# State-space layer with causal convolution, gated norm and mixture-of-experts FFN

A Trainium2 kernel in raw Bass, and a series of changes to it. Each change is traced through the code, then its result is given.

The kernel runs eight tiles of 512 tokens, and each engine executes its own `Fori` loop over them. TensorE writes PSUM through two accumulator banks, a ring of three `a_bank` slots drained by ScalarE and a ring of three `d_bank` slots drained by VectorE; ScalarE does the activations, Pool the convolution history, the `cm` zeroing and the scaled and spread state operands, and the sync engine the DMAs. Many SBUF buffers, such as `hin`, `cm`, `crep` and `xres`, are views that `carve` cuts from one tensor, `arena`, so different phases of a tile reuse the same bytes. Ordering between engines comes from semaphores, many of them wrapped in `Signal`, which turns a tile number and an item name into the count to wait for. Chained vector instructions are mostly ordered by `link`, which waits for the completion of the instruction it wraps.

## The inputs

The reference program's inputs, by name, type and shape:

~~~text
L0_attn_hidden_states: float32 [4, 1024, 256]
L0_attn_W_in: float32 [256, 4640]
L0_attn_b_in: float32 [4640]
L0_attn_conv_w: float32 [2560, 4]
L0_attn_conv_b: float32 [2560]
L0_attn_A_log: float32 [32]
L0_attn_D_param: float32 [32]
L0_attn_dt_bias: float32 [32]
L0_attn_norm_w: float32 [2048]
L0_attn_W_out: float32 [2048, 256]
L0_attn_b_out: float32 [256]
L0_attn_mup_vector: float32 [4640]
L0_ffn_W_router: float32 [8, 256]
L0_ffn_W_sgate: float32 [1, 256]
L0_ffn_Ws_gate_up: float32 [256, 1408]
L0_ffn_Ws_down: float32 [704, 256]
L0_ffn_We_gate_up: float32 [8, 256, 352]
L0_ffn_We_down: float32 [8, 176, 256]
~~~

## The kernel

This version passes the check below. Parts that the changes do not touch are left out, as marked.

~~~python
from contextlib import ExitStack
import concourse.bass as bass
from concourse import mybir
ALU = mybir.AluOpType
ACT = mybir.ActivationFunctionType
AX = mybir.AxisListType
F32 = mybir.dt.float32
F16 = mybir.dt.float16
BF16 = mybir.dt.bfloat16
U32 = mybir.dt.uint32
ABSMAX = bass.bass_isa.ReduceOp.absmax
P = 128
D = 256
KC = D // P
TT = 512
Q = TT // P
H, HP, G, S = 32, 64, 8, 32
DS = H * HP
NX = DS // P
NB = G * S // P
NCONV = NX + 2 * NB
TAPS = 4
E = 8
I_SH, I_MOE = 704, 176
FI = I_SH + E * I_MOE
NF = -(-FI // P)
TAIL = I_MOE % 32
PARTS = [E] * (I_SH // 32) + [e for e in range(E) for _ in range(I_MOE // 32)] + [E + 1 + i for i in range(E * TAIL // 32)]
EPS = 1e-5
DECAY_FLOOR = -104.0
A_LOG_TOP = 80.0
UP = 256.0
RA = RD = 3
CONV_ORDER = [NX, NX + 1, NX + 2, NX + 3] + list(range(NX))
FFN_LAG = 3
TILES = 8
V_LINKS = 103
class Signal:
    def __init__(self, sem, names, first=()):
        self.sem, self.n, self.n0 = sem, len(names), len(first)
        self.pos = {name: i for i, name in enumerate(names)}
        self.first = {name: i for i, name in enumerate(first)}
        assert len(self.pos) == len(names)
    def at(self, t, name):
        if t is None:
            return self.first[name] + 1
        return self.n0 + t * self.n + self.pos[name] + 1
    def before(self, t, name, k):
        i = self.pos[name]
        return self.n0 + t * self.n + max(0, i - k + 1)
# ... lines 51 to 66 left out
def ring_d():
    out = ["comb", "cum", "suffix"]
    for n in range(NF):
        out += [("up", n), ("bc", n)]
    out += [("xt", 0, r) for r in range(4)] + [("bt", 0), ("st", 0)]
    for s in range(Q * G):
        q, g = divmod(s, G)
        out.append(("y", s))
        if q + 1 < Q:
            out += {2: [("xt", q + 1, 0)], 4: [("xt", q + 1, 1)], 5: [("bt", q + 1)], 6: [("xt", q + 1, 2)],
                    7: [("xt", q + 1, 3), ("st", q + 1)]}.get(g, [])
    return out + ["xn0", "xn1", "gt", "small", "rt"] + [("rb", g) for g in range(G)] + ["ot0", "ot1"]
def layer_program(nc, x, w_in, w_small, w_gu, w_out, w_down, par, rows, constf, constb, out):
    ctx = ExitStack()
    with ctx:
        def sb(name, shape, dt):
            return ctx.enter_context(nc.sbuf_tensor(name, shape, dt))
        def sem(name):
            return ctx.enter_context(nc.semaphore(name))
# ... lines 86 to 93 left out
        NIN = 2 * NX + 2 * NB
# ... lines 95 to 100 left out
        mup, b_in, conv_w, conv_b, d_par, norm_w, b_out = views
        row = sb("row", [P, 4, H], F32)
        cf = sb("cf", [P, constf.shape[1]], F32)
        ident, tri_u, tri_s = cf[:, 0:P], cf[:, P:2 * P], cf[:, 2 * P:3 * P]
        onehot = cf[:, 3 * P:3 * P + G * G].rearrange("p (g k) -> p g k", g=G)
        lower = cf[:, 3 * P + G * G:3 * P + G * G + E * E].rearrange("p (a b) -> p a b", b=E)
        cb = sb("cb", [P, constb.shape[1]], BF16)
        identb, maskneg = cb[:, 0:P], cb[:, P:2 * P]
        sel, negsel = cb[:, 2 * P:2 * P + H], cb[:, 2 * P + H:2 * P + 2 * H]
        seltail = cb[:, 2 * P + 2 * H:3 * P + 2 * H]
        ev_scale = sb("ev_scale", [P, NIN], F32)
        ev_bias = sb("ev_bias", [P, NIN], F32)
        carrier = sb("carrier", [P, 1], F32)
        one = sb("one", [P, 1], F32)
        amax = sb("amax", [P, 3], F32)
        gmax = sb("gmax", [P, 3], F32)
        pow2 = sb("pow2", [P, 3], F32)
        up_s = sb("up_s", [P, 3], F32)
        down_s = sb("down_s", [P, 3], F32)
        neg_a = sb("neg_a", [P, H], F32)
        half = sb("half", [P, Q], F32)
        halfg = sb("halfg", [P, Q * G], F32)
        keep_v = sb("keep_v", [P, 1], F32)
        keep_p = sb("keep_p", [P, 1], F32)
        xbc = sb("xbc", [P, NCONV, TT], F32)
        xh = sb("xh", [P, KC, TT], F16)
        xl = sb("xl", [P, KC, TT], F16)
        out_t = sb("out_t", [P, KC, TT], F32)
# ... lines 129 to 152 left out
        ARENA = G * 4 * HP + 8192
# ... lines 154 to 156 left out
        def carve(n):
            at[0] += n
            assert at[0] <= ARENA
            return arena[:, at[0] - n:at[0]]
        UW = TT + TAPS - 1
# ... lines 162 to 189 left out
        bank = [ctx.enter_context(nc.psum_tensor(f"bank{i}", [P, TT], F32)) for i in range(8)]
        acc_bank, a_bank, d_bank = bank[0:2], bank[2:5], bank[5:8]
        RAW, RDW = ring_a(), ring_d()
        PREP = ["xn0", "xn1", "small"]
# ... lines 194 to 205 left out
        d_full = Signal(sem("d_full"), RDW, PREP)
        d_done = Signal(sem("d_done"), RDW, PREP)
        s_chain = sem("s_chain")
        s_u = Signal(sem("s_u"), [("pad", n) for n in range(NCONV)])
        s_hist = Signal(sem("s_hist"), [("hist", n) for n in range(NCONV)])
        s_conv = Signal(sem("s_conv"), list(range(NCONV)))
        s_silu = Signal(sem("s_silu"), list(range(NCONV)))
        s_cmb = Signal(sem("s_cmb"), ["cmb", "da", "cmbb", "cumb"])
        s_down = Signal(sem("s_down"), list(range(NF)))
        s_ffn = sem("s_ffn")
        s_wend = sem("s_wend")
        s_crep = [sem(f"s_crep{b}") for b in range(2)]
        s_cmz = sem("s_cmz")
        s_cm = [sem(f"s_cm{b}") for b in range(2)]
        s_cs = Signal(sem("s_cs"), [(q, b) for q in range(Q) for b in range(2)])
        s_g = Signal(sem("s_g"), [(q, b) for q in range(Q) for b in range(2)])
        s_m = Signal(sem("s_m"), list(range(Q * G)))
        s_carry = sem("s_carry")
        s_sbd = Signal(sem("s_sbd"), [(q, b) for q in range(Q) for b in range(2)])
        s_y = Signal(sem("s_y"), list(range(NX)))
        s_sq = Signal(sem("s_sq"), list(range(NX)))
        s_gs = Signal(sem("s_gs"), list(range(NX)))
        s_gv = sem("s_gv")
        s_x = sem("s_x")
# ... lines 230 to 237 left out
        s_rp = sem("s_rp")
        s_yn = Signal(sem("s_yn"), list(range(0, NX, 2)))
        s_yh = Signal(sem("s_yh"), list(range(NX)))
        s_yl = Signal(sem("s_yl"), list(range(NX)))
        s_wo = Signal(sem("s_wo"), list(range(NX)))
        s_out_t = sem("s_out_t")
        s_out = sem("s_out")
        block = ctx.enter_context(nc.Block())
        def rows_of(n):
            return P if n < NF - 1 else FI - (NF - 1) * P
        def span(q):
            return slice(q * P, (q + 1) * P)
        def carry_vector():
            nc.vector.tensor_copy(carrier[:, :], keep_v[:, :])
        @block.sync
        def _(sp):
            sp.dma_start(parm[:, :], par).then_inc(s_const, 16)
            sp.dma_start(row[:, :, :], rows).then_inc(s_const, 16)
            n_in = raw_in.shape[1] // 4
            for i in range(4):
                sp.dma_start(raw_in[:, i * n_in:(i + 1) * n_in], w_in[:, i * n_in:(i + 1) * n_in]).then_inc(s_raw[0], 16)
            n_gu = raw_gu.shape[1] // 4
            for i in range(4):
                sp.dma_start(raw_gu[:, i * n_gu:(i + 1) * n_gu], w_gu[:, i * n_gu:(i + 1) * n_gu]).then_inc(s_raw[1], 16)
            sp.dma_start(cf[:, :], constf).then_inc(s_const, 16)
            sp.dma_start(cb[:, :], constb.bitcast(BF16)).then_inc(s_const, 16)
            sp.dma_start(wsm[:, :, :], w_small).then_inc(s_const, 16)
            sp.dma_start(wd[:, :, :], w_down).then_inc(s_const, 16)
            sp.wait_ge(s_lo, 4)
            sp.wait_ge(s_hi, 4)
            sp.dma_start(raw_out, w_out).then_inc(s_raw[2], 16)
            sp.wait_ge(s_lo, 8)
            sp.wait_ge(s_hi, 8)
            sp.dma_start(xld, x[0]).then_inc(s_x, 16)
            with sp.Fori(0, TILES) as t:
                sp.wait_ge(s_ffn, t + 1)
                sp.wait_ge(s_cmz, t + 1)
                sp.wait_ge(s_silu.sem, s_silu.at(t, NCONV - 1))
                for q in range(Q):
                    for b in range(2):
                        if q:
                            sp.wait_ge(s_g.sem, s_g.at(t, (q - 1, b)))
                        for r in range(4):
                            k = slice(S * r, S * (r + 1))
                            sp.dma_start(cm[k, 4 * b + r, :], xbc[k, NX + NB + b, span(q)]).then_inc(s_cm[b], 16)
                        if q:
                            sp.wait_ge(d_full.sem, d_full.at(t, ("y", G * (q - 1) + 4 * b + 3)))
                        for h in range(4):
                            for r in range(4):
                                sp.dma_start(crep[S * h:S * (h + 1), 4 * b + r, :],
                                             xbc[S * r:S * (r + 1), NX + NB + b, span(q)]).then_inc(s_crep[b], 16)
                sp.wait_ge(d_done.sem, d_done.at(t, ("y", Q * G - 1)))
                sp.dma_start(xld, x[t + 1]).then_inc(s_x, 16)
                sp.wait_ge(s_out, 16 * t)
                sp.dma_start(xres, x[t]).then_inc(s_xres, 16)
                sp.wait_ge(d_done.sem, d_done.at(t, "ot1"))
                sp.dma_start(out[t], xres).then_inc(s_out, 16)
            sp.wait_ge(s_out, 16 * TILES)
        @block.tensor
        def _(pe):
            mm = nc.tensor.matmul
            def a_slot(t, item):
                pe.wait_ge(a_done.sem, a_done.before(t, item, RA))
                return a_bank[a_done.pos[item] % RA]
            def d_slot(t, item):
                if t is None:
                    return d_bank[d_done.first[item]]
                pe.wait_ge(d_done.sem, d_done.before(t, item, RD))
                return d_bank[d_done.pos[item] % RD]
            def pairs(o, wh, wl, rh, rl, start=True, stop=True):
                mm(o, wh, rh, start=start, stop=False)
                mm(o, wh, rl, start=False, stop=False)
                return mm(o, wl, rh, start=False, stop=stop)
            def project(o, wh, wl):
                for c in range(KC):
                    last = pairs(o, wh[c], wl[c], xh[:, c, :], xl[:, c, :], start=c == 0, stop=c == KC - 1)
                return last
            def in_block(t, item, k):
                cols = slice(k * P, (k + 1) * P)
                b = a_slot(t, item)
                project(b[:, :], [win_h[:, c, cols] for c in range(KC)],
                        [win_l[:, c, cols] for c in range(KC)]).then_inc(a_full.sem, 1)
# ... lines 320 to 339 left out
            def ffn_down(t, n):
                m = rows_of(n)
                pe.wait_ge(d_done.sem, d_done.at(t, ("bc", n)))
                if n == 0:
                    pe.wait_ge(s_out_t, t)
                for c in range(KC):
                    last = mm(acc_bank[c][:, :], wd[0:m, n, c * P:(c + 1) * P], hin[n % 3][0:m, :],
                              start=n == 0, stop=n == NF - 1)
                last.then_inc(s_down.sem, 1)
            def prep_tokens(t, k):
                pe.wait_ge(s_xn, k + 1)
                for c in range(KC):
                    b = d_slot(t, f"xn{c}")
                    for q in range(Q):
                        last = nc.tensor.transpose(b[:, span(q)], xld[:, q, c * P:(c + 1) * P], ident)
                    last.then_inc(d_full.sem, 1)
            def prep_small(t):
                pe.wait_ge(d_done.sem, d_done.at(t, "xn1"))
                b = d_slot(t, "small")
                w = H + E + 1
                for q in range(Q):
                    for c in range(KC):
                        last = mm(b[:, q * w:(q + 1) * w], x32[:, c, span(q)], wsm[:, c, :],
                                  start=c == 0, stop=c == KC - 1)
                last.then_inc(d_full.sem, 1)
            def decay_and_cb(t, q, b):
                eo = a_slot(t, ("E", q, b))
                if q == 0:
                    pe.wait_ge(s_ffn, t + 1)
                    pe.wait_ge(s_cmb.sem, s_cmb.at(t, "cumb"))
                else:
                    pe.wait_ge(s_m.sem, s_m.at(t, G * (q - 1) + 4 * b + 3))
                for r in range(4):
                    g = 4 * b + r
                    for h in range(4):
                        e = mm(eo[S * h:S * (h + 1), span(r)], sel[0:96, 4 * g + h:4 * g + h + 1].broadcast_to([96, S]),
                               cumb[:, span(q)], start=True, stop=True, skip_group_check=True)
                e.then_inc(a_full.sem, 1)
                pe.wait_ge(s_cm[b], 4 * 16 * (t * Q + q + 1))
                for r in range(4):
                    c = mm(acc_bank[b][:, span(r)], xbc[:, NX + b, span(q)], cm[:, 4 * b + r, :], start=True, stop=True)
                c.then_inc(s_g.sem, 1)
            def diff(t, s):
                q, g = divmod(s, G)
                b = a_slot(t, ("diff", s))
                mm(b[:, :], cumb[:, span(q)], negsel[0:96, 4 * g:4 * g + 4].unsqueeze(2).broadcast_to([96, 4, P]),
                   start=True, stop=False)
                for h in range(4):
                    mm(b[:, span(h)], sel[0:96, 4 * g + h:4 * g + h + 1].broadcast_to([96, P]),
                              cumb[:, span(q)], start=False, stop=False, skip_group_check=True)
                mm(b[:, :], identb, maskneg.unsqueeze(1).broadcast_to([P, 4, P]), start=False,
                   stop=True).then_inc(a_full.sem, 1)
            def x_tokens(t, q, r):
                b = d_slot(t, ("xt", q, r))
                for k in range(4):
                    last = nc.tensor.transpose(b[:, span(k)], xbc[:, 4 * r + k, span(q)], ident)
                last.then_inc(d_full.sem, 1)
            def b_tokens(t, q):
                b = d_slot(t, ("bt", q))
                for k in range(NB):
                    last = nc.tensor.transpose(b[:, span(k)], xbc[:, NX + k, span(q)], ident)
                last.then_inc(d_full.sem, 1)
            def states(t, q):
                b = d_slot(t, ("st", q))
                pe.wait_ge(d_done.sem, d_done.at(t, ("xt", q, 3)))
                pe.wait_ge(d_done.sem, d_done.at(t, ("bt", q)))
                for g in range(G):
                    for h in range(4):
                        last = mm(b[S * h:S * (h + 1), g * HP:(g + 1) * HP], bp[:, g, h, :],
                                  xd[:, (4 * g + h) * HP:(4 * g + h + 1) * HP], start=True, stop=True,
                                  skip_group_check=True)
                last.then_inc(d_full.sem, 1)
            def mix(t, s):
# ... lines 413 to 415 left out
                if g % 4 == 0:
                    pe.wait_ge(s_cs.sem, s_cs.at(t, (q, g // 4)))
                    if q:
                        pe.wait_ge(s_sbd.sem, s_sbd.at(t, (q - 1, g // 4)))
                    else:
                        pe.wait_ge(s_sbd.sem, t * s_sbd.n)
                for pr in range(2):
                    for e in range(2):
# ... lines 424 to 432 left out
            with pe.Fori(0, TILES) as t:
                pe.wait_ge(s_xh.sem, s_xh.n0 + t * s_xh.n)
                pe.wait_ge(s_xl.sem, s_xl.n0 + t * s_xl.n)
                for n in range(NCONV):
                    in_block(t, ("u", n), NX + CONV_ORDER[n])
                    if n == 1:
# ... lines 439 to 448 left out
                        b = d_slot(t, "suffix")
                        mm(b[:, 0:Q * H], tri_s, da[:, :, :], start=True, stop=True).then_inc(d_full.sem, 1)
                    if n >= FFN_LAG:
                        ffn_block(t, n - FFN_LAG)
                    if n > FFN_LAG:
                        ffn_down(t, n - FFN_LAG - 1)
                ffn_down(t, NF - 1)
                pe.wait_ge(s_silu.sem, s_silu.at(t, NCONV - 1))
                for r in range(4):
                    x_tokens(t, 0, r)
# ... lines 459 to 479 left out
                def square_sum(n):
                    pe.wait_ge(s_sq.sem, s_sq.at(t, n))
                    mm(acc_bank[1][0:G, :], onehot[:, n // 2, :], sq[n % 2], start=n == 0,
                       stop=n == NX - 1).then_inc(s_gs.sem, 1)
                for n in range(NX):
                    in_block(t, ("z", n), n)
                    if n >= 2:
                        square_sum(n - 2)
                square_sum(NX - 2)
                square_sum(NX - 1)
                prep_tokens(t, t + 1)
                pe.wait_ge(s_gv, t + 1)
                b = d_slot(t, "gt")
                for q in range(Q):
                    last = mm(b[:, q * G:(q + 1) * G], gv[:, span(q)], ident[0:G, 0:G], start=True, stop=True)
                last.then_inc(d_full.sem, 1)
                prep_small(t)
                pe.wait_ge(s_pow.sem, s_pow.at(t, "gn"))
                b = d_slot(t, "rt")
                for q in range(Q):
                    last = nc.tensor.transpose(b[0:G, span(q)], grt[:, q * G:(q + 1) * G], ident)
                last.then_inc(d_full.sem, 1)
                def spread_norm(g):
                    b = d_slot(t, ("rb", g))
                    mm(b[:, :], sel[0:96, g:g + 1].broadcast_to([96, P]), rstdb[:, :], start=True,
                       stop=True).then_inc(d_full.sem, 1)
                pe.wait_ge(s_rp, t + 1)
                spread_norm(0)
# ... lines 508 to 527 left out
        def _(act):
            fn = nc.scalar.activation
            for j, raw, hi in ((0, raw_in, win_h[:, :, :].rearrange("p c n -> p (c n)")),
# ... lines 531 to 537 left out
                if j == 0:
                    act.wait_ge(s_alog, 1)
                    fn(neg_a[:, :], row[:, 3, :], ACT.Exp).then_inc(s_expa, 1)
            def prep(t, k):
                for c in range(KC):
                    act.wait_ge(d_done.sem, d_done.at(t, f"xn{c}"))
                    fn(xh[:, c, :], x32[:, c, :], ACT.Copy).then_inc(s_xh.sem, 1)
                act.wait_ge(s_exi, k + 1)
                fn(ex[:, :, :], exi[:, :, :], ACT.Exp).then_inc(s_ex, 1)
            prep(None, 0)
            with act.Fori(0, TILES) as t:
                act.wait_ge(s_out_t, t)
                def conv_silu(n):
                    act.wait_ge(s_conv.sem, s_conv.at(t, n))
                    fn(xbc[:, CONV_ORDER[n], :], acc[n % 3], ACT.Silu).then_inc(s_silu.sem, 1)
                for n in range(NCONV):
                    k = NX + CONV_ORDER[n]
                    act.wait_ge(a_full.sem, a_full.at(t, ("u", n)))
                    if n >= 3:
                        act.wait_ge(s_conv.sem, s_conv.at(t, n - 3))
                        act.wait_ge(s_hist.sem, s_hist.at(t, ("hist", n - 3)))
                    fn(u[n % 3][:, TAPS - 1:UW], a_bank[a_full.pos[("u", n)] % RA][:, :], ACT.Identity,
                       bias=ev_bias[:, k:k + 1], scale=ev_scale[:, k:k + 1]).then_inc(a_done.sem, 1)
# ... lines 561 to 574 left out
                def decay(q, b):
                    act.wait_ge(a_full.sem, a_full.at(t, ("E", q, b)))
                    if q:
                        act.wait_ge(s_cs.sem, s_cs.at(t, (q - 1, b)))
                        act.wait_ge(d_done.sem, d_done.at(t, ("st", q - 1)))
                    fn(eb[:, 4 * b:4 * b + 4, :], a_bank[a_full.pos[("E", q, b)] % RA][:, :], ACT.Exp).then_inc(a_done.sem, 1)
                def decays(s):
                    act.wait_ge(a_full.sem, a_full.at(t, ("diff", s)))
                    if s >= 2:
                        act.wait_ge(s_m.sem, s_m.at(t, s - 2))
                    fn(lb[s % 2], a_bank[a_full.pos[("diff", s)] % RA][:, :], ACT.Exp).then_inc(a_done.sem, 1)
# ... lines 586 to 597 left out
                def square(n):
                    act.wait_ge(s_y.sem, s_y.at(t, n))
                    if n >= 2:
                        act.wait_ge(s_gs.sem, s_gs.at(t, n - 2))
                    fn(sq[n % 2], xbc[:, n, :], ACT.Square).then_inc(s_sq.sem, 1)
                act.wait_ge(d_done.sem, d_done.at(t, ("y", Q * G - 1)))
                act.wait_ge(s_cs.sem, s_cs.at(t, (Q - 1, 1)))
                for n in range(NX):
                    act.wait_ge(a_full.sem, a_full.at(t, ("z", n)))
# ... lines 607 to 614 left out
                for n in range(NX):
# ... lines 616 to 618 left out
                        act.wait_ge(d_done.sem, d_done.at(t, ("rb", n // 2)))
                    if n >= 2:
                        act.wait_ge(s_wo.sem, s_wo.at(t, n - 2))
                    fn(yh[n % 2], xbc[:, n, :], ACT.Copy).then_inc(s_yh.sem, 1)
        @block.gpsimd
        def _(pool):
            gp = nc.gpsimd
            gp.memset(half[:, :], -0.5)
            gp.memset(halfg[:, :], -0.5)
            gp.memset(one[:, :], 1.0)
            gp.memset(keep_p[:, :], 0.0)
            gp.memset(hist[:, :, :], 0.0)
            gp.memset(sc[:, :, :], 0.0)
            for split in (cmbb, cumb, rstdb):
                gp.memset(split[:, :], 0.0)
            gp.memset(w_end[:, :, :], 0.0).then_inc(s_zero, 1)
            for j in range(3):
                pool.wait_ge(s_mag, j + 1)
                gp.partition_all_reduce(gmax[:, j:j + 1], amax[:, j:j + 1], P, ABSMAX).then_inc(s_gmax, 1)
            pool.wait_ge(s_lo, 8)
            pool.wait_ge(s_hi, 8)
            gp.memset(sbd, 0.0).then_inc(s_zero, 1)
            def prep(t, k):
                pool.wait_ge(s_var, k + 1)
                gp.tensor_tensor(rstd[:, :], veps[:, :], half[:, :], ALU.pow).then_inc(s_pow.sem, 1)
            def prep_low(t):
                for c in range(KC):
                    pool.wait_ge(s_xh.sem, s_xh.at(t, c))
                    gp.tensor_tensor(xl[:, c, :], x32[:, c, :], xh[:, c, :], ALU.subtract).then_inc(s_xl.sem, 1)
            prep(None, 0)
            prep_low(None)
            with pool.Fori(0, TILES) as t:
                for n in range(NCONV + 1):
                    if n < NCONV:
                        if n >= 3:
                            pool.wait_ge(s_conv.sem, s_conv.at(t, n - 3))
                        else:
                            pool.wait_ge(s_out_t, t)
                            if n == 0:
                                pool.wait_ge(s_hist.sem, s_hist.n * t)
                                pool.wait_ge(s_zero, 2 + t)
                        gp.tensor_tensor(u[n % 3][:, 0:TAPS - 1], hist[:, CONV_ORDER[n], :],
                                         keep_p[:, 0:1].broadcast_to([P, TAPS - 1]), ALU.mult).then_inc(s_u.sem, 1)
                    if n:
                        k = n - 1
                        pool.wait_ge(a_done.sem, a_done.at(t, ("u", k)))
                        pool.wait_ge(s_u.sem, s_u.at(t, ("pad", k)))
                        gp.tensor_tensor(hist[:, CONV_ORDER[k], :], u[k % 3][:, TT:UW],
                                         one[:, 0:1].broadcast_to([P, TAPS - 1]), ALU.mult).then_inc(s_hist.sem, 1)
                pool.wait_ge(s_u.sem, s_u.at(t, ("pad", NCONV - 1)))
                pool.wait_ge(s_ffn, t + 1)
                pool.wait_ge(s_silu.sem, s_silu.at(t, NCONV - 1))
                gp.tensor_tensor(keep_p[:, :], one[:, :], keep_p[:, :], ALU.subtract).then_inc(s_zero, 1)
                def scale_c(q, b):
                    pool.wait_ge(s_crep[b], 16 * 16 * (t * Q + q + 1))
                    pool.wait_ge(a_done.sem, a_done.at(t, ("E", q, b)))
                    v = crep[:, 4 * b:4 * b + 4, :]
                    gp.tensor_tensor(v, v, eb[:, 4 * b:4 * b + 4, :], ALU.mult).then_inc(s_cs.sem, 1)
                    pool.wait_ge(s_cs.sem, s_cs.at(t, (q, b)))
                def spread(q, b):
                    if q + 1 < Q:
                        pool.wait_ge(d_done.sem, d_done.at(t, ("st", q)))
                    else:
                        pool.wait_ge(s_carry, t + 1)
                    pool.wait_ge(d_full.sem, d_full.at(t, ("y", G * q + 4 * b + 3)))
                    for h in range(4):
                        r = slice(S * h, S * (h + 1))
                        last = gp.tensor_tensor(sbd[r, 4 * b:4 * b + 4, h * HP:(h + 1) * HP], sc[r, 4 * b:4 * b + 4, :],
                                                one[r, 0:1].unsqueeze(2).broadcast_to([S, 4, HP]), ALU.mult)
                    last.then_inc(s_sbd.sem, 1)
                    pool.wait_ge(s_sbd.sem, s_sbd.at(t, (q, b)))
                gp.memset(cm, 0.0).then_inc(s_cmz, 1)
                scale_c(0, 0)
                scale_c(0, 1)
                for q in range(Q):
                    spread(q, 0)
                    if q + 1 < Q:
                        scale_c(q + 1, 0)
                    spread(q, 1)
                    if q + 1 < Q:
                        scale_c(q + 1, 1)
                prep(t, t + 1)
                prep_low(t)
                pool.wait_ge(d_done.sem, d_done.at(t, "gt"))
                gp.tensor_tensor(grt[:, :], gvt[:, :], halfg[:, :], ALU.pow).then_inc(s_pow.sem, 1)
                for n in range(NX):
                    pool.wait_ge(s_yh.sem, s_yh.at(t, n))
                    gp.tensor_tensor(yl[n % 2], xbc[:, n, :], yh[n % 2], ALU.subtract).then_inc(s_yl.sem, 1)
        @block.vector
        def _(dve):
# ... lines 709 to 711 left out
            def link(ins):
                links[0] += 1
                ins.then_inc(s_chain, 1)
                dve.wait_ge(s_chain, base[0] + links[0])
            def magnitude(j, raw):
                v.tensor_reduce(amax[:, j:j + 1], raw, AX.X, ALU.max, apply_absolute_value=True).then_inc(s_mag, 1)
            def scale(j):
                dve.wait_ge(s_gmax, j + 1)
                g, p2, up = gmax[:, j:j + 1], pow2[:, j:j + 1], up_s[:, j:j + 1]
                link(v.tensor_scalar(g, g, 1e-30, 1e36, ALU.max, ALU.min))
                link(v.tensor_scalar(p2.bitcast(U32), g.bitcast(U32), 0x7F800000, None, ALU.bitwise_and))
                link(v.reciprocal(up, p2))
                link(v.tensor_scalar(down_s[:, j:j + 1], p2, 1.0 / UP, None, ALU.mult))
                v.tensor_scalar(up, up, UP, None, ALU.mult).then_inc(s_up, 1)
            def low(j, raw, hi, lo):
                n = raw.shape[1] // 4
                dve.wait_ge(s_up, j + 1)
                for i in range(4):
                    dve.wait_ge(s_hi, 4 * j + i + 1)
                    c = slice(i * n, (i + 1) * n)
                    v.scalar_tensor_tensor(lo[:, c], raw[:, c], up_s[:, j:j + 1], hi[:, c],
                                           ALU.mult, ALU.subtract).then_inc(s_lo, 1)
            dve.wait_ge(s_const, 6 * 16)
            v.tensor_scalar(row[:, 3, :], row[:, 3, :], A_LOG_TOP, None, ALU.min).then_inc(s_alog, 1)
            v.memset(keep_v[:, :], 1.0)
            dve.wait_ge(s_raw[0], 4 * 16)
            magnitude(0, raw_in)
            scale(0)
            link(v.tensor_scalar(ev_scale[:, :], mup, down_s[:, 0:1], None, ALU.mult))
            link(v.tensor_tensor(ev_bias[:, :], mup, b_in, ALU.mult))
            low(0, raw_in, win_h[:, :, :].rearrange("p c n -> p (c n)"), win_l[:, :, :].rearrange("p c n -> p (c n)"))
            dve.wait_ge(s_expa, 1)
            link(v.tensor_scalar(neg_a[:, :], neg_a[:, :], -1.0, None, ALU.mult))
            dve.wait_ge(s_raw[1], 4 * 16)
            magnitude(1, raw_gu)
# ... lines 747 to 757 left out
            def taken(t, item):
                dve.wait_ge(d_full.sem, d_full.at(t, item))
                return d_bank[d_full.first[item] if t is None else d_full.pos[item] % RD]
            def split3(t, item, n, dst):
                b = taken(t, item)
                link(v.tensor_copy(dst[0:n, :], b[0:n, :]))
                v.tensor_tensor(sp_r[0:n, :], b[0:n, :], dst[0:n, :], ALU.subtract).then_inc(d_done.sem, 1)
                dve.wait_ge(d_done.sem, d_done.at(t, item))
                link(v.tensor_copy(sp_b[0:n, :], sp_r[0:n, :]))
                link(v.tensor_tensor(sp_r[0:n, :], sp_r[0:n, :], sp_b[0:n, :], ALU.subtract))
                v.tensor_copy(dst[32:32 + n, :], sp_b[0:n, :])
                return v.tensor_copy(dst[64:64 + n, :], sp_r[0:n, :])
            def prep_stats(k):
                dve.wait_ge(s_x, 16 * (k + 1))
                for q in range(Q):
                    ins = v.bn_stats(stat[:, q, :], xld[:, q, :])
                link(ins)
                carry_vector()
                for q in range(Q):
                    ins = v.bn_aggr(mv[:, q, :], stat[:, q, :])
                link(ins)
                v.tensor_scalar(veps[:, :], mv[:, :, 1], EPS, None, ALU.add).then_inc(s_var, 1)
            def prep_norm(t):
                dve.wait_ge(s_pow.sem, s_pow.at(t, "ln"))
                for q in range(Q):
                    ins = v.tensor_scalar(xld[:, q, :], xld[:, q, :], mv[:, q, 0:1], rstd[:, q:q + 1],
                                          ALU.subtract, ALU.mult)
                ins.then_inc(s_xn, 1)
                for c in range(KC):
                    b = taken(t, f"xn{c}")
                    v.tensor_copy(x32[:, c, :], b[:, :]).then_inc(d_done.sem, 1)
            def prep_exp(t):
# ... lines 790 to 795 left out
                def on_heads(k):
                    return row[:, k, :].unsqueeze(1).broadcast_to([P, Q, H])
                v.tensor_tensor(v_dt[:, :, :], b[:, :, 0:H], on_heads(0), ALU.add).then_inc(d_done.sem, 1)
                dve.wait_ge(d_done.sem, d_done.at(t, "small"))
                link(v.tensor_tensor(v_dt[:, :, :], v_dt[:, :, :], on_heads(1), ALU.mult))
                link(v.tensor_tensor(v_dt[:, :, :], v_dt[:, :, :], on_heads(2), ALU.add))
                v.scalar_tensor_tensor(exi[:, :, 0:H], v_dt[:, :, :], -1.0, v_dt[:, :, :], ALU.mult,
                                       ALU.min).then_inc(s_exi, 1)
            def route(t):
                link(v.tensor_reduce(lsum[:, :], ex[:, :, H:H + E], AX.X, ALU.add))
# ... lines 806 to 818 left out
            def steps(t):
# ... lines 820 to 830 left out
                link(v.tensor_tensor(da[:, :, :], dt[:, :, :], neg_a[:, :].unsqueeze(1).broadcast_to([P, Q, H]),
                                     ALU.mult))
                v.tensor_scalar(da[:, :, :], da[:, :, :], DECAY_FLOOR, None, ALU.max).then_inc(s_cmb.sem, 1)
            prep_stats(0)
            prep_norm(None)
            prep_exp(None)
            before = links[0]
            with dve.Fori(0, TILES) as t:
                links[0] = 0
                base[0] = before + t * V_LINKS
                dve.wait_ge(s_ex, t + 1)
                dve.wait_ge(s_zero, 1)
                route(t)
                steps(t)
                def conv(n):
                    k = CONV_ORDER[n]
                    uu, a = u[n % 3], acc[n % 3]
                    w = conv_w[:, TAPS * k:TAPS * (k + 1)]
                    dve.wait_ge(a_done.sem, a_done.at(t, ("u", n)))
                    dve.wait_ge(s_u.sem, s_u.at(t, ("pad", n)))
                    if n >= 3:
                        dve.wait_ge(s_silu.sem, s_silu.at(t, n - 3))
                    link(v.tensor_scalar(a, uu[:, TAPS - 1:UW], w[:, TAPS - 1:TAPS], conv_b[:, k:k + 1],
                                         ALU.mult, ALU.add))
                    for j in range(TAPS - 1):
                        ins = v.scalar_tensor_tensor(a, uu[:, j:j + TT], w[:, j:j + 1], a, ALU.mult, ALU.add)
                        if j < TAPS - 2:
                            link(ins)
                    ins.then_inc(s_conv.sem, 1)
                def inner(n):
                    m = rows_of(n)
                    h = hin[n % 3][0:m, :]
                    b = taken(t, ("up", n))
                    dve.wait_ge(a_done.sem, a_done.at(t, ("gate", n)))
                    if n >= 3:
                        dve.wait_ge(s_down.sem, s_down.at(t, n - 3))
                    v.scalar_tensor_tensor(h, b[0:m, :], down_s[0:m, 1:2], gact[n % 2][0:m, :], ALU.mult,
                                           ALU.mult).then_inc(d_done.sem, 1)
                    b = taken(t, ("bc", n))
                    dve.wait_ge(d_done.sem, d_done.at(t, ("up", n)))
                    v.tensor_tensor(h, h, b[0:m, :], ALU.mult).then_inc(d_done.sem, 1)
                for n in range(NCONV):
                    if n == 1:
                        split3(t, "comb", E + 1, cmbb).then_inc(s_cmb.sem, 1)
                        split3(t, "cum", H, cumb).then_inc(s_cmb.sem, 1)
                        b = taken(t, "suffix")
                        v.tensor_copy(tmp[:, :, :], b[:, 0:Q * H]).then_inc(d_done.sem, 1)
                    conv(n)
                    if n == FFN_LAG:
                        dve.wait_ge(s_out, 16 * t)
                    if n >= FFN_LAG:
                        inner(n - FFN_LAG)
                dve.wait_ge(s_down.sem, s_down.at(t, NF - 1))
                for c in range(KC):
                    ins = v.tensor_scalar(out_t[:, c, :], acc_bank[c][:, :], b_out[:, c:c + 1], None, ALU.add)
                ins.then_inc(s_ffn, 1)
                def steps_x(q, r):
                    b = taken(t, ("xt", q, r))
                    v.tensor_tensor(xd[:, r * TT:(r + 1) * TT].rearrange("p (h w) -> p h w", h=8),
                                    b[:, :].rearrange("p (h w) -> p h w", h=8),
                                    dt[:, q, 8 * r:8 * r + 8].unsqueeze(2).broadcast_to([P, 8, HP]),
                                    ALU.mult).then_inc(d_done.sem, 1)
                def decayed_b(q):
                    b = taken(t, ("bt", q))
                    if q == 0:
                        dve.wait_ge(s_wend, t + 1)
                    v.tensor_tensor(bp, b[:, 0:G * S].rearrange("p (g s) -> p g s", g=G).unsqueeze(2).broadcast_to([P, G, 4, S]),
                                    w_end[:, q, :].rearrange("p (g h) -> p g h", g=G).unsqueeze(3).broadcast_to([P, G, 4, S]),
                                    ALU.mult).then_inc(d_done.sem, 1)
                def new_states(q):
                    dve.wait_ge(a_done.sem, a_done.at(t, ("E", q, 1)))
                    if q:
                        dve.wait_ge(s_sbd.sem, s_sbd.at(t, (q - 1, 1)))
                    else:
                        dve.wait_ge(s_sbd.sem, t * s_sbd.n)
                    link(v.tensor_tensor(sc[:, :, :], sc[:, :, :], eb[:, :, P - 1:P].broadcast_to([P, G, HP]), ALU.mult))
                    b = taken(t, ("st", q))
                    v.tensor_tensor(sc[:, :, :], sc[:, :, :], b[:, :].rearrange("p (g w) -> p g w", g=G),
                                    ALU.add).then_inc(d_done.sem, 1)
                    if q == Q - 1:
                        dve.wait_ge(d_done.sem, d_done.at(t, ("st", q)))
                        v.tensor_scalar(sc[:, :, :], sc[:, :, :], keep_v[:, 0:1], None, ALU.mult).then_inc(s_carry, 1)
                        dve.wait_ge(s_carry, t + 1)
                        link(v.tensor_scalar(keep_v[:, :], keep_v[:, :], -1.0, 1.0, ALU.mult, ALU.add))
                def weigh(s):
                    q, g = divmod(s, G)
                    dve.wait_ge(a_done.sem, a_done.at(t, ("diff", s)))
                    dve.wait_ge(s_g.sem, s_g.at(t, (q, g // 4)))
                    if s >= 2:
                        dve.wait_ge(d_full.sem, d_full.at(t, ("y", s - 2)))
                    k = g % 4
                    v.tensor_tensor(mb[s % 2].rearrange("p (h i) -> p h i", h=4),
                                    lb[s % 2].rearrange("p (h i) -> p h i", h=4),
                                    acc_bank[g // 4][:, span(k)].unsqueeze(1).broadcast_to([P, 4, P]),
                                    ALU.mult).then_inc(s_m.sem, 1)
                def take_y(s):
                    q, g = divmod(s, G)
                    b = taken(t, ("y", s))
                    for k in range(2):
                        xx = xbc[:, 2 * g + k, span(q)]
                        ins = v.scalar_tensor_tensor(xx, xx, d_par[:, 2 * g + k:2 * g + k + 1], b[:, span(k)],
                                                     ALU.mult, ALU.add)
                    ins.then_inc(d_done.sem, 1)
                dve.wait_ge(s_hist.sem, s_hist.at(t, ("hist", NCONV - 1)))
                for r in range(4):
                    steps_x(0, r)
# ... lines 937 to 954 left out
                for n in range(NX):
                    dve.wait_ge(a_done.sem, a_done.at(t, ("z", n)))
                    v.tensor_tensor(xbc[:, n, :], xbc[:, n, :], sz[n % 2], ALU.mult).then_inc(s_y.sem, 1)
                    if n == 4:
                        prep_stats(t + 1)
                dve.wait_ge(s_gs.sem, s_gs.at(t, NX - 1))
                v.tensor_scalar(gv, acc_bank[1][0:G, :], float(G) / DS, EPS, ALU.mult, ALU.add).then_inc(s_gv, 1)
                prep_norm(t)
                b = taken(t, "gt")
# ... lines 964 to 976 left out
                for j in range(2):
                    b = taken(t, f"ot{j}")
                    res = xres[:, 2 * j:2 * j + 2, :]
                    v.tensor_tensor(res, res, b[:, :].rearrange("p (q d) -> p q d", q=2), ALU.add).then_inc(d_done.sem, 1)
                assert links[0] == V_LINKS, links[0]
def kernel(L0_attn_hidden_states, L0_attn_W_in, L0_attn_b_in, L0_attn_conv_w, L0_attn_conv_b, L0_attn_A_log,
# ... lines 983 to 988 left out
    def on_p(a):
        a = np.asarray(a)
        return a.reshape((-1, P) + a.shape[1:]).swapaxes(0, 1)
    def flat(a):
        return np.ascontiguousarray(a.reshape(P, -1))
# ... lines 994 to 1003 left out
    def inner(k):
        experts = [gu_e[e][:, k * I_MOE:(k + 1) * I_MOE] for e in range(E)]
        return np.concatenate([gu_s[:, k * I_SH:(k + 1) * I_SH]] + [w[:, :main] for w in experts]
                              + [w[:, main:] for w in experts], axis=1)
# ... lines 1008 to 1028 left out
    args = [nc.dram_tensor(k, a.shape, mybir.dt.from_np(a.dtype), kind="ExternalInput").ap() for k, a in arrays.items()]
    out = nc.dram_tensor("out", (TILES, P, Q, D), F32, kind="ExternalOutput").ap()
# ... lines 1031 to 1034 left out
~~~

## The check

Each version is built for the chip and then run in the instruction-level simulator with its race detector on. The run must end, and the outputs must be finite and agree with the reference within bounds. A version can fail by a data race (a PSUM bank conflict among them), a semaphore race, a deadlock, NaN or inf, wrong values, a read of memory that it has not written, or a refusal by the build. The simulator fills memory that was never written with NaN and refuses most reads of bytes that still belong to an earlier tile.

## Change 1, to the kernel above

~~~diff
--- before.py
+++ after.py
@@ -110,8 +110,6 @@
         seltail = cb[:, 2 * P + 2 * H:3 * P + 2 * H]
         ev_scale = sb("ev_scale", [P, NIN], F32)
         ev_bias = sb("ev_bias", [P, NIN], F32)
-        carrier = sb("carrier", [P, 1], F32)
-        one = sb("one", [P, 1], F32)
         amax = sb("amax", [P, 3], F32)
         gmax = sb("gmax", [P, 3], F32)
         pow2 = sb("pow2", [P, 3], F32)
@@ -247,8 +245,8 @@
             return P if n < NF - 1 else FI - (NF - 1) * P
         def span(q):
             return slice(q * P, (q + 1) * P)
-        def carry_vector():
-            nc.vector.tensor_copy(carrier[:, :], keep_v[:, :])
+        def settle(eng):
+            eng.wait_ge(s_zero, 1)
         @block.sync
         def _(sp):
             sp.dma_start(parm[:, :], par).then_inc(s_const, 16)
@@ -270,9 +268,9 @@
             sp.wait_ge(s_hi, 8)
             sp.dma_start(xld, x[0]).then_inc(s_x, 16)
             with sp.Fori(0, TILES) as t:
+                sp.wait_ge(s_silu.sem, s_silu.at(t, NCONV - 1))
                 sp.wait_ge(s_ffn, t + 1)
                 sp.wait_ge(s_cmz, t + 1)
-                sp.wait_ge(s_silu.sem, s_silu.at(t, NCONV - 1))
                 for q in range(Q):
                     for b in range(2):
                         if q:
@@ -490,8 +488,9 @@
                 prep_tokens(t, t + 1)
                 pe.wait_ge(s_gv, t + 1)
                 b = d_slot(t, "gt")
+                settle(pe)
                 for q in range(Q):
-                    last = mm(b[:, q * G:(q + 1) * G], gv[:, span(q)], ident[0:G, 0:G], start=True, stop=True)
+                    last = nc.tensor.transpose(b[:, q * G:(q + 1) * G], gv[:, span(q)], ident[0:G, 0:G])
                 last.then_inc(d_full.sem, 1)
                 prep_small(t)
                 pe.wait_ge(s_pow.sem, s_pow.at(t, "gn"))
@@ -625,7 +624,6 @@
             gp = nc.gpsimd
             gp.memset(half[:, :], -0.5)
             gp.memset(halfg[:, :], -0.5)
-            gp.memset(one[:, :], 1.0)
             gp.memset(keep_p[:, :], 0.0)
             gp.memset(hist[:, :, :], 0.0)
             gp.memset(sc[:, :, :], 0.0)
@@ -663,12 +661,11 @@
                         k = n - 1
                         pool.wait_ge(a_done.sem, a_done.at(t, ("u", k)))
                         pool.wait_ge(s_u.sem, s_u.at(t, ("pad", k)))
-                        gp.tensor_tensor(hist[:, CONV_ORDER[k], :], u[k % 3][:, TT:UW],
-                                         one[:, 0:1].broadcast_to([P, TAPS - 1]), ALU.mult).then_inc(s_hist.sem, 1)
+                        settle(pool)
+                        gp.tensor_copy(hist[:, CONV_ORDER[k], :], u[k % 3][:, TT:UW]).then_inc(s_hist.sem, 1)
                 pool.wait_ge(s_u.sem, s_u.at(t, ("pad", NCONV - 1)))
-                pool.wait_ge(s_ffn, t + 1)
-                pool.wait_ge(s_silu.sem, s_silu.at(t, NCONV - 1))
-                gp.tensor_tensor(keep_p[:, :], one[:, :], keep_p[:, :], ALU.subtract).then_inc(s_zero, 1)
+                settle(pool)
+                gp.tensor_scalar(keep_p[:, :], keep_p[:, :], -1.0, 1.0, ALU.mult, ALU.add).then_inc(s_zero, 1)
                 def scale_c(q, b):
                     pool.wait_ge(s_crep[b], 16 * 16 * (t * Q + q + 1))
                     pool.wait_ge(a_done.sem, a_done.at(t, ("E", q, b)))
@@ -681,12 +678,15 @@
                     else:
                         pool.wait_ge(s_carry, t + 1)
                     pool.wait_ge(d_full.sem, d_full.at(t, ("y", G * q + 4 * b + 3)))
+                    settle(pool)
                     for h in range(4):
                         r = slice(S * h, S * (h + 1))
-                        last = gp.tensor_tensor(sbd[r, 4 * b:4 * b + 4, h * HP:(h + 1) * HP], sc[r, 4 * b:4 * b + 4, :],
-                                                one[r, 0:1].unsqueeze(2).broadcast_to([S, 4, HP]), ALU.mult)
+                        last = gp.tensor_copy(sbd[r, 4 * b:4 * b + 4, h * HP:(h + 1) * HP], sc[r, 4 * b:4 * b + 4, :])
                     last.then_inc(s_sbd.sem, 1)
                     pool.wait_ge(s_sbd.sem, s_sbd.at(t, (q, b)))
+                pool.wait_ge(s_ffn, t + 1)
+                pool.wait_ge(s_silu.sem, s_silu.at(t, NCONV - 1))
+                settle(pool)
                 gp.memset(cm, 0.0).then_inc(s_cmz, 1)
                 scale_c(0, 0)
                 scale_c(0, 1)
@@ -772,7 +772,7 @@
                 for q in range(Q):
                     ins = v.bn_stats(stat[:, q, :], xld[:, q, :])
                 link(ins)
-                carry_vector()
+                settle(dve)
                 for q in range(Q):
                     ins = v.bn_aggr(mv[:, q, :], stat[:, q, :])
                 link(ins)
~~~

The change removes `carrier` and `one`, replaces the Pool products with `one` by copies and a `tensor_scalar`, makes the `gv` product a transpose, adds `settle` waits, and moves Pool's `s_ffn` and `s_silu` waits. Two things are to be checked: whether `keep_p` flips only after the last pad product has read it, and whether the `memset` of `cm` still follows every earlier use of its bytes.

Only the pad products and the flip read `keep_p`, all on Pool. A tile has 20 pads with one `s_u` increment each, and `pool.wait_ge(s_u.sem, s_u.at(t, ("pad", NCONV - 1)))`, value 20t + 20, still stands before the flip. Every pad covers 128 partitions, so each core takes its own 16 in order and pad 19's completion covers the rest. The flip raises `s_zero`; after two setup increments, `pool.wait_ge(s_zero, 2 + t)` holds tile t's first pad until t flips have landed.

The `s_ffn` and `s_silu` waits now stand, with a `settle`, just before `gp.memset(cm, 0.0)`. `s_ffn` follows the tile's last FFN matmul, and the Trainium skill's TensorE page states that matmuls complete in program order, so the previous tile's matmuls on `cm` and the DMAs they awaited are over. For other views of the same bytes, the `memset` stands behind the same two counts as in the passing kernel above.

`settle` needs one `s_zero` increment, which Pool's `w_end` memset gives before Pool waits for anything. `spread` keeps an `s_cs` wait, or the previous `spread`'s `s_sbd` wait, ahead of it and its own `s_sbd` wait behind. `link(ins)` orders `bn_aggr` after `bn_stats`.

Verdict: it passes the check.

Result: the version passed the check.

## Change 2, on top of change 1

~~~diff
--- before.py
+++ after.py
@@ -245,8 +245,6 @@
             return P if n < NF - 1 else FI - (NF - 1) * P
         def span(q):
             return slice(q * P, (q + 1) * P)
-        def settle(eng):
-            eng.wait_ge(s_zero, 1)
         @block.sync
         def _(sp):
             sp.dma_start(parm[:, :], par).then_inc(s_const, 16)
@@ -488,7 +486,6 @@
                 prep_tokens(t, t + 1)
                 pe.wait_ge(s_gv, t + 1)
                 b = d_slot(t, "gt")
-                settle(pe)
                 for q in range(Q):
                     last = nc.tensor.transpose(b[:, q * G:(q + 1) * G], gv[:, span(q)], ident[0:G, 0:G])
                 last.then_inc(d_full.sem, 1)
@@ -655,16 +652,14 @@
                             if n == 0:
                                 pool.wait_ge(s_hist.sem, s_hist.n * t)
                                 pool.wait_ge(s_zero, 2 + t)
-                        gp.tensor_tensor(u[n % 3][:, 0:TAPS - 1], hist[:, CONV_ORDER[n], :],
-                                         keep_p[:, 0:1].broadcast_to([P, TAPS - 1]), ALU.mult).then_inc(s_u.sem, 1)
+                        gp.tensor_scalar(u[n % 3][:, 0:TAPS - 1], hist[:, CONV_ORDER[n], :], keep_p[:, 0:1], 1.0,
+                                         ALU.mult, ALU.mult).then_inc(s_u.sem, 1)
                     if n:
                         k = n - 1
                         pool.wait_ge(a_done.sem, a_done.at(t, ("u", k)))
                         pool.wait_ge(s_u.sem, s_u.at(t, ("pad", k)))
-                        settle(pool)
                         gp.tensor_copy(hist[:, CONV_ORDER[k], :], u[k % 3][:, TT:UW]).then_inc(s_hist.sem, 1)
                 pool.wait_ge(s_u.sem, s_u.at(t, ("pad", NCONV - 1)))
-                settle(pool)
                 gp.tensor_scalar(keep_p[:, :], keep_p[:, :], -1.0, 1.0, ALU.mult, ALU.add).then_inc(s_zero, 1)
                 def scale_c(q, b):
                     pool.wait_ge(s_crep[b], 16 * 16 * (t * Q + q + 1))
@@ -678,15 +673,21 @@
                     else:
                         pool.wait_ge(s_carry, t + 1)
                     pool.wait_ge(d_full.sem, d_full.at(t, ("y", G * q + 4 * b + 3)))
-                    settle(pool)
                     for h in range(4):
                         r = slice(S * h, S * (h + 1))
                         last = gp.tensor_copy(sbd[r, 4 * b:4 * b + 4, h * HP:(h + 1) * HP], sc[r, 4 * b:4 * b + 4, :])
-                    last.then_inc(s_sbd.sem, 1)
-                    pool.wait_ge(s_sbd.sem, s_sbd.at(t, (q, b)))
+                        if h < 3:
+                            continue
+                        last.then_inc(s_sbd.sem, 1)
+                def own_rows(q, b):
+                    if q:
+                        pool.wait_ge(s_g.sem, s_g.at(t, (q - 1, b)))
+                    for r in range(4):
+                        k = slice(S * r, S * (r + 1))
+                        last = gp.tensor_copy(cm[k, 4 * b + r, :], xbc[k, NX + NB + b, span(q)])
+                    last.then_inc(s_cm.sem, 1)
                 pool.wait_ge(s_ffn, t + 1)
                 pool.wait_ge(s_silu.sem, s_silu.at(t, NCONV - 1))
-                settle(pool)
                 gp.memset(cm, 0.0).then_inc(s_cmz, 1)
                 scale_c(0, 0)
                 scale_c(0, 1)
@@ -772,7 +773,6 @@
                 for q in range(Q):
                     ins = v.bn_stats(stat[:, q, :], xld[:, q, :])
                 link(ins)
-                settle(dve)
                 for q in range(Q):
                     ins = v.bn_aggr(mv[:, q, :], stat[:, q, :])
                 link(ins)
~~~

The change removes `settle` and its calls, turns the pad product into a `tensor_scalar`, drops the `s_sbd` self-wait in `spread`, and adds a function `own_rows`. Two things are to be checked: whether the `sbd` copies are ordered against `mix` and later Pool work by the remaining waits, and whether the code that runs fills `cm` and raises `s_cm` as `decay_and_cb` expects, given the definition of `own_rows`.

`spread` raises `s_sbd` once, on the h = 3 copy, so the count per (q, b) is unchanged. `mix` waits for `s_sbd.at(t, (q - 1, g // 4))`, and `spread` first waits for the `y` item whose matmuls last read that half of `sbd`. Against `mix` the copies are ordered.

Later Pool work is another matter. Pool hands an instruction's partitions to its cores counting from the start partition, so the h = 1 copy of `spread(0, 0)` has core 0 read partitions 32–47. Next comes `scale_c(1, 0)` over 128 partitions, where core 2 reads 32–47. The Trainium skill's GPSIMD page says consecutive Pool instructions are no barrier between cores. `scale_c` waits for `s_crep[0]` and the `E` item's `a_done`; neither chain passes through `s_sbd`. The last Pool completion awaited is the `s_cs` of `scale_c(0, 1)`, before these copies.

`own_rows` is never called, so its `s_cm.sem` on a list never runs; the sync DMAs still fill `cm` and add 64 per (q, b). The two cores' reads of partitions 32–47 remain unordered.

Verdict: it fails with a data race.

Result: the version failed with a data race.

~~~text
RaceCondition: Serialization hazard (Pool instruction with Q7 core 0 reading SBUF partitions 32-47 then Pool instruction with Q7 core 2 reading SBUF partitions 32-47): the earlier instruction is Pool instruction #68 and engine Pool is only synchronized with Pool instructions through #66 when the current instruction issues; two Q7 cores both reading, or both writing, the same 16 SBUF partitions at the same time can corrupt data and hang the Pool engine (seen on trn2 hardware). Make the Pool engine wait for the earlier instruction's completion before it issues the current one.
Earlier instruction:
I-3767 :  PL TensorCopy out=[dt.float32@arena_set+327744:[[10240, 32], [256, 4], [1, 64]]] in=[dt.float32@sc_set+16384:[[512, 32], [1, 256]]] 
Current instruction:
[cut]
~~~

## Change 3, on top of change 1

~~~diff
--- before.py
+++ after.py
@@ -214,7 +214,7 @@
         s_wend = sem("s_wend")
         s_crep = [sem(f"s_crep{b}") for b in range(2)]
         s_cmz = sem("s_cmz")
-        s_cm = [sem(f"s_cm{b}") for b in range(2)]
+        s_cm = Signal(sem("s_cm"), [(q, b) for q in range(Q) for b in range(2)])
         s_cs = Signal(sem("s_cs"), [(q, b) for q in range(Q) for b in range(2)])
         s_g = Signal(sem("s_g"), [(q, b) for q in range(Q) for b in range(2)])
         s_m = Signal(sem("s_m"), list(range(Q * G)))
@@ -245,8 +245,6 @@
             return P if n < NF - 1 else FI - (NF - 1) * P
         def span(q):
             return slice(q * P, (q + 1) * P)
-        def settle(eng):
-            eng.wait_ge(s_zero, 1)
         @block.sync
         def _(sp):
             sp.dma_start(parm[:, :], par).then_inc(s_const, 16)
@@ -270,14 +268,8 @@
             with sp.Fori(0, TILES) as t:
                 sp.wait_ge(s_silu.sem, s_silu.at(t, NCONV - 1))
                 sp.wait_ge(s_ffn, t + 1)
-                sp.wait_ge(s_cmz, t + 1)
                 for q in range(Q):
                     for b in range(2):
-                        if q:
-                            sp.wait_ge(s_g.sem, s_g.at(t, (q - 1, b)))
-                        for r in range(4):
-                            k = slice(S * r, S * (r + 1))
-                            sp.dma_start(cm[k, 4 * b + r, :], xbc[k, NX + NB + b, span(q)]).then_inc(s_cm[b], 16)
                         if q:
                             sp.wait_ge(d_full.sem, d_full.at(t, ("y", G * (q - 1) + 4 * b + 3)))
                         for h in range(4):
@@ -373,7 +365,7 @@
                         e = mm(eo[S * h:S * (h + 1), span(r)], sel[0:96, 4 * g + h:4 * g + h + 1].broadcast_to([96, S]),
                                cumb[:, span(q)], start=True, stop=True, skip_group_check=True)
                 e.then_inc(a_full.sem, 1)
-                pe.wait_ge(s_cm[b], 4 * 16 * (t * Q + q + 1))
+                pe.wait_ge(s_cm.sem, s_cm.at(t, (q, b)))
                 for r in range(4):
                     c = mm(acc_bank[b][:, span(r)], xbc[:, NX + b, span(q)], cm[:, 4 * b + r, :], start=True, stop=True)
                 c.then_inc(s_g.sem, 1)
@@ -488,7 +480,6 @@
                 prep_tokens(t, t + 1)
                 pe.wait_ge(s_gv, t + 1)
                 b = d_slot(t, "gt")
-                settle(pe)
                 for q in range(Q):
                     last = nc.tensor.transpose(b[:, q * G:(q + 1) * G], gv[:, span(q)], ident[0:G, 0:G])
                 last.then_inc(d_full.sem, 1)
@@ -655,42 +646,51 @@
                             if n == 0:
                                 pool.wait_ge(s_hist.sem, s_hist.n * t)
                                 pool.wait_ge(s_zero, 2 + t)
-                        gp.tensor_tensor(u[n % 3][:, 0:TAPS - 1], hist[:, CONV_ORDER[n], :],
-                                         keep_p[:, 0:1].broadcast_to([P, TAPS - 1]), ALU.mult).then_inc(s_u.sem, 1)
+                        gp.tensor_scalar(u[n % 3][:, 0:TAPS - 1], hist[:, CONV_ORDER[n], :], keep_p[:, 0:1], 1.0,
+                                         ALU.mult, ALU.mult).then_inc(s_u.sem, 1)
                     if n:
                         k = n - 1
                         pool.wait_ge(a_done.sem, a_done.at(t, ("u", k)))
                         pool.wait_ge(s_u.sem, s_u.at(t, ("pad", k)))
-                        settle(pool)
                         gp.tensor_copy(hist[:, CONV_ORDER[k], :], u[k % 3][:, TT:UW]).then_inc(s_hist.sem, 1)
                 pool.wait_ge(s_u.sem, s_u.at(t, ("pad", NCONV - 1)))
-                settle(pool)
                 gp.tensor_scalar(keep_p[:, :], keep_p[:, :], -1.0, 1.0, ALU.mult, ALU.add).then_inc(s_zero, 1)
                 def scale_c(q, b):
                     pool.wait_ge(s_crep[b], 16 * 16 * (t * Q + q + 1))
                     pool.wait_ge(a_done.sem, a_done.at(t, ("E", q, b)))
                     v = crep[:, 4 * b:4 * b + 4, :]
                     gp.tensor_tensor(v, v, eb[:, 4 * b:4 * b + 4, :], ALU.mult).then_inc(s_cs.sem, 1)
-                    pool.wait_ge(s_cs.sem, s_cs.at(t, (q, b)))
                 def spread(q, b):
                     if q + 1 < Q:
                         pool.wait_ge(d_done.sem, d_done.at(t, ("st", q)))
                     else:
                         pool.wait_ge(s_carry, t + 1)
                     pool.wait_ge(d_full.sem, d_full.at(t, ("y", G * q + 4 * b + 3)))
-                    settle(pool)
                     for h in range(4):
                         r = slice(S * h, S * (h + 1))
                         last = gp.tensor_copy(sbd[r, 4 * b:4 * b + 4, h * HP:(h + 1) * HP], sc[r, 4 * b:4 * b + 4, :])
-                    last.then_inc(s_sbd.sem, 1)
-                    pool.wait_ge(s_sbd.sem, s_sbd.at(t, (q, b)))
+                        if h < 3:
+                            continue
+                        last.then_inc(s_sbd.sem, 1)
+                def own_rows(q, b):
+                    if q:
+                        pool.wait_ge(s_g.sem, s_g.at(t, (q - 1, b)))
+                    for r in range(4):
+                        k = slice(S * r, S * (r + 1))
+                        last = gp.tensor_copy(cm[k, 4 * b + r, :], xbc[k, NX + NB + b, span(q)])
+                    last.then_inc(s_cm.sem, 1)
                 pool.wait_ge(s_ffn, t + 1)
                 pool.wait_ge(s_silu.sem, s_silu.at(t, NCONV - 1))
-                settle(pool)
                 gp.memset(cm, 0.0).then_inc(s_cmz, 1)
+                pool.wait_ge(s_cmz, t + 1)
+                own_rows(0, 0)
+                own_rows(0, 1)
                 scale_c(0, 0)
                 scale_c(0, 1)
                 for q in range(Q):
+                    if q + 1 < Q:
+                        own_rows(q + 1, 0)
+                        own_rows(q + 1, 1)
                     spread(q, 0)
                     if q + 1 < Q:
                         scale_c(q + 1, 0)
@@ -772,7 +772,6 @@
                 for q in range(Q):
                     ins = v.bn_stats(stat[:, q, :], xld[:, q, :])
                 link(ins)
-                settle(dve)
                 for q in range(Q):
                     ins = v.bn_aggr(mv[:, q, :], stat[:, q, :])
                 link(ins)
~~~

The change fills the `cm` blocks with Pool copies in `own_rows` in place of sync DMAs, makes `s_cm` a `Signal`, and removes `settle` and the Pool self-waits on `s_cs` and `s_sbd`. Two things are to be checked: whether each `s_g` wait in `own_rows` can be met without Pool work queued behind it, and whether `cm` writes stay ordered against the `memset` and the matmuls reading them.

`own_rows(q + 1, b)` waits for `s_g` of (q, b), raised by `decay_and_cb`. That function needs `s_cm` for (q, b), from an `own_rows` call already issued, and for q > 0 the `s_m` of the previous quarter. The `s_cs` of quarter q and the `s_sbd` of quarter q − 1, which `mix` needs, are queued ahead too. No such `s_g` wait depends on Pool work behind it.

`pool.wait_ge(s_cmz, t + 1)` puts the copies after the `memset`. The `s_cm` wait puts the matmuls after the copies, and `s_g`, raised on the last of four matmuls, puts the next copies after the reads. `cm` itself is ordered.

The third place is the step from `own_rows(0, 1)` to `scale_c(0, 0)`. Pool counts cores from an instruction's start partition, so the r = 1 copy has core 0 read partitions 32–47 of `xbc`. `scale_c` spans 128 partitions, and its core 2 reads 32–47. Between them Pool waits only for `s_crep[0]` and `a_done`, whose producers need no `own_rows` copy. Pool's last awaited completion is the `memset`, so both cores can read those partitions at once.

Verdict: it fails with a data race.

Result: the version failed with a data race.

~~~text
RaceCondition: Serialization hazard (Pool instruction with Q7 core 0 reading SBUF partitions 32-47 then Pool instruction with Q7 core 2 reading SBUF partitions 32-47): the earlier instruction is Pool instruction #70 and engine Pool is only synchronized with Pool instructions through #64 when the current instruction issues; two Q7 cores both reading, or both writing, the same 16 SBUF partitions at the same time can corrupt data and hang the Pool engine (seen on trn2 hardware). Make the Pool engine wait for the earlier instruction's completion before it issues the current one.
Earlier instruction:
I-3679 :  PL TensorCopy out=[dt.float32@arena_set+333440:[[10240, 32], [1, 128]]] in=[dt.float32@xbc_set+337408:[[10240, 32], [1, 128]]] 
Current instruction:
[cut]
~~~

## Change 4, to the kernel above

~~~diff
--- before.py
+++ after.py
@@ -772,7 +772,6 @@
                 for q in range(Q):
                     ins = v.bn_stats(stat[:, q, :], xld[:, q, :])
                 link(ins)
-                carry_vector()
                 for q in range(Q):
                     ins = v.bn_aggr(mv[:, q, :], stat[:, q, :])
                 link(ins)
@@ -876,8 +875,6 @@
                         b = taken(t, "suffix")
                         v.tensor_copy(tmp[:, :, :], b[:, 0:Q * H]).then_inc(d_done.sem, 1)
                     conv(n)
-                    if n == FFN_LAG:
-                        dve.wait_ge(s_out, 16 * t)
                     if n >= FFN_LAG:
                         inner(n - FFN_LAG)
                 dve.wait_ge(s_down.sem, s_down.at(t, NF - 1))
~~~

The change removes the `carry_vector` call between `bn_stats` and `bn_aggr` in `prep_stats`, and the vector engine's wait on `s_out` before the first `inner` of each tile. Two things are to be checked: whether `bn_aggr` reads `stat` only after all `bn_stats` writes have landed, and whether every buffer `inner` writes is ordered after the previous tile's output DMA has read `xres`.

`link(ins)` wraps the last of the four `bn_stats`: it raises `s_chain` on completion and waits for that count before anything further issues. The vector queue is strict FIFO, so the three earlier `bn_stats` are done too. `carry_vector` wrote only `carrier` and was not linked, so `V_LINKS` stays 103. `bn_aggr` is ordered.

`inner` writes one SBUF buffer, `hin[n % 3]`, and `s_out` reports the DMA `out[t]`, which reads `xres`. Both are views of `arena`, and the removed wait, placed directly before a tile's first `inner`, guarded those shared bytes.

The sync engine issues the DMA of tile t − 1 after `ot1` and goes on to tile t without waiting for it. In tile t the vector engine passes `route`, `steps` and the first `conv` calls to `inner`, whose waits are `d_full`, `a_done`, `s_down` and `d_done`. The other wait inside the loop, `sp.wait_ge(s_out, 16 * t)`, follows the last `y` item, long after every `inner`. From tile 1 on, the `scalar_tensor_tensor` into `h` can overwrite `arena` bytes that the output DMA is still reading.

Verdict: it fails with a data race.

Result: the version failed with a data race.

~~~text
RaceCondition: Single-core race (core 0)
WRITE(arena) without proper synchronization with prior op READ(arena) that updates s_out to 16, but this WRITE only waited on s_out >= 0. The prior op is SDMA packets on HWDGE queue of SP (qSPDynamicHW) engines 0,1,2,3,4,5,6,7,8,9,10,11,12,13,14,15 (#178 on engine 0).
Prior Instruction I-305 :  SP DMACopy wait:S[d_done]>=R[SP_tmp_302] out=[dt.float32@out_set:R[SP_tmp_299][[1024, 128], [1, 1024]], R64[SP_bcreg1_lo:SP_bcreg1_hi]] in=[dt.float32@arena_set+7168:[[10240, 128], [1, 1024]], R64[SP_bcreg1_lo:SP_bcreg1_hi]] queue=qSPDynamicHW mode=Copy oob_is_err=True cce_op=AluOpType.bypass single_packet=False ant_dge_precooked=True  update:S[s_out]+=16
[cut]
~~~
